# A change to a kernel

A Trainium2 kernel in raw Bass. Each change is traced through the code before it is run; then its result is given, and at the end why.

## The inputs

From the reference program:

~~~python
kernel_name = 'mk_flamingo_gated_d1_seqx_r8_e5e71d'
~~~

The reference program's inputs, by name, type and shape:

~~~text
x: float32 [32, 128, 128]
ctx_2048: float32 [32, 128, 256]
mask_BxS2_fk1: float32 [32, 128]
g_xattn: float32 [1]
g_ffn: float32 [1]
L0_xattn_W_src: float32 [256, 256]
L0_xattn_b_src: float32 [256]
L0_xattn_W_tgt: float32 [128, 128]
L0_xattn_b_tgt: float32 [128]
L0_xattn_W_out: float32 [128, 256]
L0_xattn_b_out: float32 [128]
L0_ffn_router_w: float32 [8, 128]
L0_ffn_w1: float32 [8, 128, 512]
L0_ffn_w2: float32 [8, 512, 128]
~~~

## The kernel

This version passes the check below. Parts that the changes do not touch are left out, as marked.

~~~python
from contextlib import ExitStack
import concourse.bass as bass
from concourse import mybir
F32 = mybir.dt.float32
BF16 = mybir.dt.bfloat16
U32 = mybir.dt.uint32
I32 = mybir.dt.int32
F32R = mybir.dt.float32r
ALU = mybir.AluOpType
ACT = mybir.ActivationFunctionType
AX = mybir.AxisListType
BATCH = 32
T = 128
D = 128
SRC = 256
FCH = SRC // 128
HEADS = 8
HD = D // HEADS
HALF = HEADS // 2
VPAD = 32
EXPERTS = 8
HID = 512
HCH = HID // 128
GROUP = 4
GROUPS = BATCH // GROUP
EPS = 1e-5
SCALE = float(HD) ** -0.5
MASKED = 1e30
LAG_PROJ = 4
LAG_SCORE = 5
LAG_ST = 6
LAG_PV = 7
LAG_O = 8
LAG_OUT = 3
LAG_ROUTE = 4
LAG_SEND = 5
DRAINED = GROUPS + LAG_SEND
ROW = D + 2
CAP = BATCH * T
REGION = CAP + 128
PICKS = 2 * BATCH * T
RING = 8
XRING = 4
LAG_UP = 1
LAG_DOWN = 2
SLOTS = PICKS // 128 + EXPERTS - 1
SPARE = SLOTS - PICKS // 128
NOWHERE = 1 << 20
SENDS = (range(0), range(0, 3), range(3, 6), range(6, 8))
KQ = 4
def each_step(eng, body):
    for g in range(DRAINED):
        for k in range(GROUP):
            body(g, k)
def sequence(g, k, lag):
    n = GROUP * g + (k - lag)
    if isinstance(n, int) and not 0 <= n < BATCH:
        return None
    return n
def group(g, lag):
    n = g - lag
    if isinstance(n, int) and not 0 <= n < GROUPS:
        return None
    return n
def outbox(G):
    shared = GROUPS - LAG_ROUTE
    if not isinstance(G, int) or G <= shared:
        return 0, G
    i = (G - shared) % 2
    return i, (G - shared - i) // 2 + (shared if i == 0 else 0)
def each_slot(eng, body):
    for r in range(RING):
        body(0, r)
    with eng.Fori(1, SLOTS // RING) as q:
        for r in range(RING):
            body(q, r)
    for n in range(SLOTS // RING * RING, SLOTS + LAG_DOWN):
        body(n // RING, n % RING)
def slot_of(q, r, lag):
    j = RING * q + (r - lag)
    if isinstance(j, int) and not 0 <= j < SLOTS:
        return None
    return j
def wait(eng, sem, value):
    if not isinstance(value, int) or value > 0:
        eng.wait_ge(sem, value)
def gated_cross_attention_moe(nc, x, ctxT, mask, weights, vectors, w1, w2, ident_c, tables_c,
                              integers_c, rows, picked, out):
    with ExitStack() as stack:
        def sb(name, shape, dt=F32):
            return stack.enter_context(nc.sbuf_tensor(name, shape, dt))
        def bank(name, cols=512):
            return stack.enter_context(nc.psum_tensor(name, [128, cols], F32))
        def sem(name):
            return stack.enter_context(nc.semaphore(name))
        ident = sb("ident", [128, 128])
        tables = sb("tables", [128, HEADS + SLOTS + EXPERTS + 128 + EXPERTS * EXPERTS])
        headmask = tables[:, 0:HEADS]
        iota = tables[:, HEADS:HEADS + SLOTS + EXPERTS]
        iota8 = iota[:, 0:EXPERTS]
        strict = tables[:, HEADS + SLOTS + EXPERTS:HEADS + SLOTS + EXPERTS + 128]
        below = tables[:, HEADS + SLOTS + EXPERTS + 128:].rearrange("p (a b) -> p a b", a=EXPERTS)
        integers = sb("integers", [128, PICKS // 128 + 2], I32)
        dest = integers[:, 0:PICKS // 128].rearrange("p (b k) -> p b k", k=2)
        padmeta = integers[:, PICKS // 128:]
        strict_b = sb("strict_b", [128, 128], BF16)
        ones_b = sb("ones_b", [128, 128], BF16)
        padrow = sb("padrow", [128, ROW])
        regions = sb("regions", [128, EXPERTS])
        wts = sb("wts", [128, FCH * SRC + D + 2 * D + 128 + 3])
        wsrc = wts[:, 0:FCH * SRC].rearrange("p (c o) -> p c o", c=FCH)
        wtgt = wts[:, FCH * SRC:FCH * SRC + D]
        wout = wts[:, FCH * SRC + D:FCH * SRC + 3 * D]
        router = wts[:, FCH * SRC + 3 * D:FCH * SRC + 3 * D + 128]
        bkey = wts[:, FCH * SRC + 3 * D + 128:FCH * SRC + 3 * D + 129]
        bqry = wts[:, FCH * SRC + 3 * D + 129:FCH * SRC + 3 * D + 130]
        bval = wts[:, FCH * SRC + 3 * D + 130:]
        vecs = sb("vecs", [128, D + 2])
        bout = vecs[:, 0:D]
        gates = vecs[:, D:]
        wout_g = sb("wout_g", [128, 2, D])
        bout_g = sb("bout_g", [128, D])
        tgates = sb("tgates", [128, 2])
        w1s = sb("w1s", [128, EXPERTS, HID])
        w2s = sb("w2s", [128, EXPERTS, HCH, D])
        maskbc = sb("maskbc", [128, BATCH * T])
        maskn = sb("maskn", [BATCH, T])
        pen = sb("pen", [128, BATCH * T], BF16)
        pencol = sb("pencol", [128, BATCH])
        headcol = sb("headcol", [128, HALF])
        negident = sb("negident", [128, 128], F32R)
        scratch = sb("scratch", [128, 32])
        pscratch = sb("pscratch", [128, 32])
        ascratch = sb("ascratch", [128, 2])
        minus_half = sb("minus_half", [128, GROUP])
        xs = sb("xs", [128, BATCH, D])
        ctxs = sb("ctxs", [128, GROUP, FCH, T])
        xn = sb("xn", [128, GROUP, D])
        xnT = sb("xnT", [128, 2, T])
        kT = sb("kT", [128, KQ, T])
        qT = sb("qT", [128, KQ, T])
        kblk = sb("kblk", [128, KQ, HALF, T])
        qblk = sb("qblk", [128, KQ, HALF, T])
        vals = sb("vals", [128, 4, HEADS, VPAD])
        probT = sb("probT", [128, 2, HEADS, T])
        rowmax = sb("rowmax", [128, KQ, HEADS], F32R)
        oT = sb("oT", [128, 2, T])
        rsum = sb("rsum", [128, 2, HEADS])
        on = sb("on", [128, GROUP, D])
        onT = sb("onT", [128, GROUP, T])
        st1 = sb("st1", [128, GROUP, 6])
        mv1 = sb("mv1", [128, GROUP, 2])
        ve1 = sb("ve1", [128, GROUP])
        nm1 = sb("nm1", [128, GROUP])
        rs1 = sb("rs1", [128, GROUP])
        mr1 = sb("mr1", [128, GROUP])
        st2 = sb("st2", [128, GROUP, 6])
        mv2 = sb("mv2", [128, GROUP, 2])
        ve2 = sb("ve2", [128, GROUP])
        nm2 = sb("nm2", [128, GROUP])
        rs2 = sb("rs2", [128, GROUP])
        x2n = sb("x2n", [128, GROUP, D])
        x2nT = sb("x2nT", [128, GROUP, T])
        lmax = sb("lmax", [128, GROUP])
        lcen = sb("lcen", [128, GROUP, EXPERTS])
        lexp = sb("lexp", [128, GROUP, EXPERTS])
        lsum = sb("lsum", [128, GROUP])
        linv = sb("linv", [128, GROUP])
        topp = sb("topp", [128, GROUP, 2])
        top = sb("top", [128, GROUP, 8])
        topi = sb("topi", [128, GROUP, 8], U32)
        topf = sb("topf", [128, GROUP, 8])
        tsum = sb("tsum", [128, GROUP])
        tinv = sb("tinv", [128, GROUP])
        tw = sb("tw", [128, GROUP])
        sel = sb("sel", [128, 2, GROUP, EXPERTS])
        sel_b = sb("sel_b", [128, GROUP, EXPERTS], BF16)
        before = sb("before", [128, EXPERTS], BF16)
        picks = sb("picks", [128, EXPERTS])
        place = sb("place", [128, GROUP, EXPERTS])
        placed = sb("placed", [128, 2, GROUP, EXPERTS])
        pos = sb("pos", [128, 2, GROUP])
        posi = sb("posi", [128, 2, 2, GROUP], I32)
        xr = sb("xr", [128, 2, 2, GROUP, ROW])
        total = sb("total", [128, EXPERTS])
        more = sb("more", [128, EXPERTS, BATCH])
        nslots = sb("nslots", [128, EXPERTS])
        upto = sb("upto", [128, EXPERTS, EXPERTS])
        ends = sb("ends", [128, EXPERTS])
        past = sb("past", [128, SLOTS, EXPERTS])
        gone = sb("gone", [128, SLOTS, EXPERTS])
        sexp = sb("sexp", [128, SLOTS])
        sgone = sb("sgone", [128, SLOTS])
        srow = sb("srow", [128, SLOTS])
        slot_row = sb("slot_row", [128, SLOTS], I32)
        slot_exp = sb("slot_exp", [128, SLOTS], I32)
        prow = sb("prow", [128, EXPERTS])
        pad_row = sb("pad_row", [128, EXPERTS], I32)
        xg = sb("xg", [128, RING, ROW])
        xt = sb("xt", [128, XRING, 128])
        w1c = sb("w1c", [128, 2, HID])
        yo = sb("yo", [128, RING, D])
        hid = probT[:, :, 0:HCH, :]
        yb = [half.rearrange("p (g b k d) -> p g b k d", b=GROUP, k=2, d=D)[:, g]
              for half in (w1s[:, :, :].rearrange("p e h -> p (e h)"), maskbc[:, :])
              for g in range(GROUPS // 2)]
        ps_ts = bank("ps_ts", 2 * 512)
        ps_st = bank("ps_st", 2 * 512)
        ps_score = [ps_ts[:, 0:512], ps_ts[:, 512:1024]]
        ps_xT = bank("ps_xT")
        ps_proj = bank("ps_proj")
        ps_o = bank("ps_o")
        ps_tail = bank("ps_tail")
        ps_y = [ps_proj, ps_o]
        ps_x = [ps_xT, ps_tail]
        s_ident = sem("s_ident")
        s_wts = sem("s_wts")
        s_tables = sem("s_tables")
        s_ints = sem("s_ints")
        s_mask0 = sem("s_mask0")
        s_mask = sem("s_mask")
        s_w1 = sem("s_w1")
        s_ffnw = sem("s_ffnw")
        s_x = sem("s_x")
        s_ctx = [sem(f"s_ctx{i}") for i in range(GROUP)]
        s_zero = sem("s_zero")
        s_pool0 = sem("s_pool0")
        s_gate = sem("s_gate")
        s_setup = sem("s_setup")
        s_ones = sem("s_ones")
        s_bias = sem("s_bias")
        s_pad0 = sem("s_pad0")
        s_pen = sem("s_pen")
        s_maskT = sem("s_maskT")
        s_pencol = sem("s_pencol")
        s_late = sem("s_late")
        s_st1 = sem("s_st1")
        s_nm1 = sem("s_nm1")
        s_ln1 = sem("s_ln1")
        s_rs1 = sem("s_rs1")
        s_mr1 = sem("s_mr1")
        s_xn = sem("s_xn")
        s_xb = sem("s_xb")
        s_xT = sem("s_xT")
        s_xnT = sem("s_xnT")
        s_proj = sem("s_proj")
        s_k = sem("s_k")
        s_q = sem("s_q")
        s_v = sem("s_v")
        s_xo = sem("s_xo")
        s_kblk = sem("s_kblk")
        s_qblk = sem("s_qblk")
        s_sc = sem("s_sc")
        s_max = sem("s_max")
        s_st = sem("s_st")
# ... lines 256 to 291 left out
        f_settled = sem("f_settled")
        s_yb = [sem(f"s_yb{i}") for i in range(GROUPS)]
        s_y1 = sem("s_y1")
        s_y2 = sem("s_y2")
        s_out = sem("s_out")
        ROUTE = 23
        SELECTED = 18
        STATS = 2 * GROUP
        POS = 5
        SEND = 16 * 2 * GROUP
        PLAN = 16
        PAD_ROWS = 3
# ... lines 304 to 308 left out
        ROWS = (slice(0, 64), slice(64, 128))
        def flat(ap):
            return ap.rearrange("p a b -> p (a b)")
        def heads(ap):
            return ap.rearrange("p (h s) -> p h s", h=HALF)
        def seqs(ap):
            return ap.rearrange("p (b s) -> p b s", b=GROUP)
        def experts_of(engine, first, count):
            at = (slot_exp[0:1, first:first + count] if isinstance(first, int)
                  else slot_exp[0:1, bass.ds(first, count)])
            _, values = nc.values_load_multi_w_load_instructions(
                at, engines=[engine], min_val=0, max_val=EXPERTS - 1,
                skip_runtime_bounds_check_because="the plan takes the minimum with the last expert")
            return [bass.ds(v, 1) for v in values]
        block = stack.enter_context(nc.Block())
        @block.sync
        def _(sp):
            def row_of(at, highest):
                return nc.values_load(
                    at, engines=[mybir.EngineType.SP], min_val=0, max_val=highest,
                    skip_runtime_bounds_check_because="no expert has more than CAP rows, and no "
                    "slot past an expert's last one starts behind SPARE slots of zeros")
# ... lines 331 to 364 left out
            loads(2, experts=True)
            with sp.Fori(3, GROUPS - 1) as g:
                loads(g)
            loads(GROUPS - 1, more=False)
            for e in range(EXPERTS):
                sp.dma_start(w2s[:, e, :, :], w2[e, :, :].rearrange("(c p) d -> p c d", p=128)
                             ).then_inc(s_ffnw, 16)
            sp.wait_ge(s_pad0, 2)
            sp.dma_start(rows[EXPERTS * REGION:EXPERTS * REGION + 128 * SPARE, :]
                         .rearrange("(i p) c -> p i c", p=128),
                         padrow[:, :].unsqueeze(1).broadcast_to([128, SPARE, ROW])).then_inc(s_pads, 16)
            sp.wait_ge(s_plan, PAD_ROWS)
            for e in range(EXPERTS):
                r = row_of(pad_row[0:1, e:e + 1], EXPERTS * REGION - 128)
                sp.dma_start(rows[bass.ds(r, 128), :], padrow[:, :]).then_inc(s_pads, 16)
            sp.wait_ge(s_plan, PLAN)
            first = [row_of(slot_row[0:1, r:r + 1], (EXPERTS + 1) * REGION - 128) for r in range(RING)]
            sp.wait_ge(s_pads, 16 * (1 + EXPERTS))
            for i, used in (outbox(GROUPS - 2), outbox(GROUPS - 1)):
                sp.wait_ge(s_send[i], SEND * (used + 1))
            for r in range(RING):
                sp.dma_start(xg[:, r, :], rows[bass.ds(first[r], 128), :]).then_inc(f_load[r], 16)
            def load(j, r):
                at = row_of(slot_row[0:1, j:j + 1] if isinstance(j, int)
                            else slot_row[0:1, bass.ds(j, 1)], (EXPERTS + 1) * REGION - 128)
                sp.wait_ge(f_send[r], 2 * (j - r))
                sp.dma_start(xg[:, r, :], rows[bass.ds(at, 128), :]).then_inc(f_load[r], 16)
            with sp.Fori(1, SLOTS // RING) as q:
                for r in range(RING):
                    load(RING * q + r, r)
            for j in range(SLOTS // RING * RING, SLOTS):
                load(j, j % RING)
            for r in range(RING):
                sp.wait_ge(f_send[r], 16 * len(range(r, SLOTS, RING)))
            for G in range(GROUPS):
                sp.dma_start(yb[G], picked_v[:, GROUP * G:GROUP * (G + 1), :, :]).then_inc(s_yb[G], 16)
            sp.wait_ge(s_out, 16 * GROUPS)
        @block.gpsimd
        def _(pool):
            nc.gpsimd.memset(minus_half[:, :], -0.5).then_inc(s_zero, 1)
            nc.gpsimd.memset(vals[:, :, :, :], 0.0).then_inc(s_zero, 1)
            pool.wait_ge(s_zero, 2)
            nc.gpsimd.memset(vals[:, :, :, HD:HD + 1], 1.0).then_inc(s_pool0, 1)
            def step(g, k):
                G = group(g, 0)
                if k == 1 and G is not None:
                    pool.wait_ge(s_ln1, G + 1)
                    wait(pool, s_xn, GROUP * G)
                    nc.gpsimd.tensor_tensor(rs1[:, :], ve1[:, :], minus_half[:, :],
                                            ALU.pow).then_inc(s_rs1, 1)
                    pool.wait_ge(s_rs1, G + 1)
                    pool.wait_ge(s_nm1, G + 1)
                    nc.gpsimd.tensor_tensor(mr1[:, :], nm1[:, :], rs1[:, :], ALU.mult).then_inc(s_mr1, 1)
                G = group(g, LAG_OUT)
                if k == 2 and G is not None:
                    pool.wait_ge(s_ln2, G + 1)
                    wait(pool, s_x2n, GROUP * G)
                    nc.gpsimd.tensor_tensor(rs2[:, :], ve2[:, :], minus_half[:, :],
                                            ALU.pow).then_inc(s_rs2, 1)
                n = sequence(g, k, LAG_PROJ)
                if n is not None:
                    r = (k - LAG_PROJ) % KQ
                    if isinstance(n, int) and n == 0:
                        pool.wait_ge(s_late, 2)
                    pool.wait_ge(s_k, n + 1)
                    wait(pool, s_sc, n - 3)
                    nc.gpsimd.tensor_tensor(
                        kblk[:, r, :, :], kT[:, r, :].unsqueeze(1).broadcast_to([128, HALF, T]),
                        headcol[:, :].unsqueeze(2).broadcast_to([128, HALF, T]), ALU.mult).then_inc(s_kblk, 1)
                    pool.wait_ge(s_q, n + 1)
                    wait(pool, s_st, n - 3)
                    nc.gpsimd.tensor_tensor(
                        qblk[:, r, :, :], qT[:, r, :].unsqueeze(1).broadcast_to([128, HALF, T]),
                        headcol[:, :].unsqueeze(2).broadcast_to([128, HALF, T]), ALU.mult).then_inc(s_qblk, 1)
                G = group(g, 1)
                if k == 0 and G is not None:
                    if isinstance(G, int) and G == 0:
                        pool.wait_ge(s_mask0, 16)
                    wait(pool, s_mask, 16 * (G - 1))
                    cols = bass.ds(GROUP * T * G, GROUP * T)
                    nc.gpsimd.tensor_scalar(pen[:, cols], maskbc[:, cols], -1.0, MASKED,
                                            ALU.add, ALU.mult).then_inc(s_pen, 1)
                G = group(g, LAG_SEND)
                if SENDS[k] and G is not None:
                    i = outbox(G)[0]
                    pool.wait_ge(s_pos, POS * G + POS)
                    pool.wait_ge(s_rt, ROUTE * G + ROUTE)
                    pool.wait_ge(s_xr, 2 * G + 2)
                    settled()
                    for t in SENDS[k]:
                        pick, b = divmod(t, GROUP)
                        nc.gpsimd.indirect_dma_start(
                            out=rows, out_offset=bass.IndirectOffsetOnAxis(
                                ap=posi[:, i, pick, b:b + 1], axis=0),
                            in_=xr[:, i, pick, b, :], in_offset=None).then_inc(s_send[i], 16)
                G = group(g, 0)
                if k == 3 and G is not None:
                    if isinstance(g, int) and g == 0:
                        pool.wait_ge(s_setup, 3)
                        pool.wait_ge(s_tables, 32)
                    pool.wait_ge(s_xn, GROUP * G + GROUP)
                    nc.gpsimd.tensor_tensor(
                        xs[:, bass.ds(GROUP * G, GROUP), :], xs[:, bass.ds(GROUP * G, GROUP), :],
                        bout_g[:, :].unsqueeze(1).broadcast_to([128, GROUP, D]),
                        ALU.add).then_inc(s_xb, 1)
            bound = pool.to_reg(PICKS - 1)
            carriers = []
            def settled():
                carriers.append(None)
                c = len(carriers) % 32
                return nc.gpsimd.tensor_tensor(pscratch[0:1, c:c + 1], minus_half[0:1, 0:1],
                                               minus_half[0:1, 0:1], ALU.add)
            each_step(pool, step)
            def send(j, r):
                pool.wait_ge(f_y, j + 1)
                wait(pool, f_settled, j)
                settled().then_inc(f_settled, 1)
                nc.gpsimd.indirect_dma_start(
                    out=picked, out_offset=bass.IndirectOffsetOnAxis(
                        ap=xg[:, r, D + 1:D + 2].bitcast(I32), axis=0),
                    in_=yo[:, r, :], in_offset=None, bounds_check=bound,
                    oob_is_err=False).then_inc(f_send[r], 16)
            for r in range(RING):
                send(r, r)
            with pool.Fori(1, SLOTS // RING) as q:
                for r in range(RING):
                    send(RING * q + r, r)
            for j in range(SLOTS // RING * RING, SLOTS):
                send(j, j % RING)
        @block.scalar
        def _(act):
            act.wait_ge(s_wts, 32)
            nc.scalar.activation(tgates[:, :], gates, ACT.Tanh).then_inc(s_gate, 1)
            def normalise(G, seqs_of):
                for b in seqs_of:
                    nc.scalar.activation(
                        xn[:, b, :], xs[:, bass.ds(GROUP * G + b, 1), :].rearrange("p o d -> p (o d)"),
                        ACT.Identity, bias=mr1[:, b:b + 1], scale=rs1[:, b:b + 1]).then_inc(s_xn, 1)
            def step(g, k):
                n = sequence(g, k, LAG_PROJ)
                if n is not None:
                    act.wait_ge(s_xT, n + 1)
                    wait(act, s_proj, n - 1)
                    nc.scalar.activation(xnT[:, (k - LAG_PROJ) % 2, :], ps_xT[:, 0:T],
                                         ACT.Copy).then_inc(s_xnT, 1)
                n = sequence(g, k, LAG_ST)
                if n is not None:
                    r = (k - LAG_ST) % 2
                    if isinstance(n, int) and n == 0:
                        act.wait_ge(s_pencol, 1)
                    act.wait_ge(s_st, n + 1)
                    wait(act, s_pv, n - 1)
                    nc.scalar.activation(
                        probT[:, r, :, :].rearrange("p (i a) t -> p i (a t)", a=2),
                        ps_st[:, :].rearrange("p (i c) -> p i c", c=2 * T), ACT.Exp, scale=SCALE,
                        bias=pencol[:, bass.ds(n, 1)]).then_inc(s_exp, 1)
                G = group(g, LAG_OUT)
                if k == 0 and G is not None:
                    act.wait_ge(s_onTp, G + 1)
                    wait(act, s_oproj, G)
                    nc.scalar.activation(flat(onT[:, :, :]), ps_tail[:, :], ACT.Copy).then_inc(s_onT, 1)
                n = sequence(g, k, LAG_PROJ)
                if n is not None:
                    act.wait_ge(s_proj, n + 1)
                    wait(act, s_st, n - 3)
                    nc.scalar.activation(kT[:, (k - LAG_PROJ) % KQ, :], ps_proj[:, 0:T], ACT.Identity,
                                         bias=bkey).then_inc(s_k, 1)
                    wait(act, s_pv, n - 3)
                    nc.scalar.activation(
                        vals[:, (k - LAG_PROJ) % 4, :, 0:HD],
                        ps_proj[:, 2 * T:3 * T].rearrange("p (h c) -> p h c", c=HD),
                        ACT.Copy).then_inc(s_v, 1)
                G = group(g, LAG_ROUTE)
                if k == 0 and G is not None:
                    act.wait_ge(s_x2Tp, G + 1)
                    wait(act, s_lg, G)
                    nc.scalar.activation(flat(x2nT[:, :, :]), ps_tail[:, :],
                                         ACT.Copy).then_inc(s_x2nT, 1)
                n = sequence(g, k, LAG_PV)
                if n is not None:
                    act.wait_ge(s_pv, n + 1)
                    wait(act, s_o, n)
                    nc.scalar.activation(flat(oT[:, :, :]), ps_o[:, 0:2 * T], ACT.Copy).then_inc(s_oT, 1)
                G = group(g, LAG_ROUTE)
                if k == 2 and G is not None:
                    act.wait_ge(s_rt, ROUTE * G + 2)
                    nc.scalar.activation(flat(lexp[:, :, :]), flat(lcen[:, :, :]),
                                         ACT.Exp).then_inc(s_lexp, 1)
                G = group(g, LAG_ROUTE)
                if k == 3 and G is not None:
                    box, used = outbox(G)
                    wait(act, s_send[box], SEND * used)
                    for i in range(2):
                        nc.scalar.activation(xr[:, box, i, :, 0:D], x2n[:, :, :],
                                             ACT.Copy).then_inc(s_xr, 1)
                G = group(g, 0)
                if k == 2 and G is not None:
                    act.wait_ge(s_mr1, G + 1)
                    wait(act, s_xT, GROUP * (G - 1) + 3)
                    normalise(G, range(3))
                if k == 3 and G is not None:
                    wait(act, s_xT, GROUP * G)
                    normalise(G, range(3, GROUP))
            each_step(act, step)
            nc.scalar.activation(ascratch[:, :], tgates[:, :], ACT.Gelu)
            def work(q, r):
                j = slot_of(q, r, 0)
                if j is not None:
                    act.wait_ge(f_xT, j + 1)
                    wait(act, f_up, j - XRING + 1)
                    nc.scalar.activation(xt[:, r % XRING, :], ps_x[r % 2][:, 0:128],
                                         ACT.Copy).then_inc(f_xt, 1)
                j = slot_of(q, r, LAG_UP)
                if j is not None:
                    i = (r - LAG_UP) % 2
                    act.wait_ge(f_up, j + 1)
                    wait(act, f_down, j - 1)
                    nc.scalar.activation(hid[:, i, :, :], heads(ps_score[i][:, :]),
                                         ACT.Gelu).then_inc(f_gelu, 1)
            each_slot(act, work)
            for G in range(GROUPS):
                act.wait_ge(s_y2, G + 1)
                act.dma_start(out_v[:, GROUP * G:GROUP * (G + 1), :],
                              xs[:, GROUP * G:GROUP * (G + 1), :]).then_inc(s_out, 16)
        @block.vector
        def _(dve):
            carriers = []
            def settled():
                carriers.append(None)
                c = len(carriers) % 32
                nc.vector.memset(scratch[:, c:c + 1], 0.0)
            def statistics(G, s, st, mv, ve, nm, done, used):
                wait(dve, used, GROUP * G)
                settled()
                for b in range(GROUP):
                    nc.vector.bn_stats(st[:, b, :], xs[:, bass.ds(GROUP * G + b, 1), :]
                                       .rearrange("p o d -> p (o d)")).then_inc(s, 1)
                dve.wait_ge(s, STATS * G + GROUP)
                settled()
                for b in range(GROUP):
                    nc.vector.bn_aggr(mv[:, b, :], st[:, b, :]).then_inc(s, 1)
                dve.wait_ge(s, STATS * G + STATS)
                nc.vector.tensor_scalar(nm[:, :], mv[:, :, 0], -1.0, None, ALU.mult).then_inc(done[0], 1)
                nc.vector.tensor_scalar(ve[:, :], mv[:, :, 1], EPS, None, ALU.add).then_inc(done[1], 1)
            def early_setup():
                dve.wait_ge(s_gate, 1)
                nc.vector.tensor_scalar(flat(wout_g[:, :, :]), wout, tgates[:, 0:1], None,
                                        ALU.mult).then_inc(s_setup, 1)
                nc.vector.tensor_scalar(bout_g[:, :], bout, tgates[:, 0:1], None,
                                        ALU.mult).then_inc(s_setup, 1)
                dve.wait_ge(s_tables, 32)
                dve.wait_ge(s_ident, 16)
                nc.vector.memset(ones_b[:, :], 1.0).then_inc(s_ones, 1)
                nc.vector.tensor_reduce(headcol[:, :], headmask.rearrange("p (i a) -> p a i", a=HALF), AX.X,
                                        ALU.add).then_inc(s_late, 1)
                nc.vector.tensor_scalar(negident[:, :], ident[:, :], -1.0, None, ALU.mult).then_inc(s_late, 1)
                dve.wait_ge(s_maskT, 1)
                nc.vector.tensor_scalar(pencol[:, :], ps_tail[:, D:D + BATCH], -1.0, MASKED,
                                        ALU.add, ALU.mult).then_inc(s_pencol, 1)
                dve.wait_ge(s_bias, 1)
                dve.wait_ge(s_setup, 2)
                nc.vector.tensor_tensor(bout_g[:, :], bout_g[:, :], ps_tail[:, 0:D],
                                        ALU.add).then_inc(s_setup, 1)
            def late_setup():
                nc.vector.memset(padrow[:, 0:D], 0.0).then_inc(s_pad0, 1)
                nc.vector.memset(before[:, :], 0.0).then_inc(s_late, 1)
                nc.vector.memset(rsum[:, :, :], 1.0).then_inc(s_late, 1)
                dve.wait_ge(s_tables, 32)
                dve.wait_ge(s_ints, 16)
                nc.vector.tensor_copy(padrow[:, D:ROW].bitcast(I32), padmeta).then_inc(s_pad0, 1)
                nc.vector.tensor_copy(strict_b[:, :], strict).then_inc(s_late, 1)
                nc.vector.tensor_scalar(regions[:, :], iota8, float(REGION), None, ALU.mult).then_inc(s_late, 1)
                dve.wait_ge(s_late, 6)
                settled()
            def routing(G):
                at = [0]
                def then(ins):
                    at[0] += 1
                    ins.then_inc(s_rt, 1)
                def done(count):
                    dve.wait_ge(s_rt, ROUTE * G + count)
                def per_expert(ap):
                    return ap.unsqueeze(2).broadcast_to([128, GROUP, EXPERTS])
                def first():
                    logits = seqs(ps_tail[:, :])[:, :, 0:EXPERTS]
                    dve.wait_ge(s_lg, G + 1)
                    then(nc.vector.tensor_reduce(lmax[:, :], logits, AX.X, ALU.max))
                    done(1)
                    then(nc.vector.tensor_tensor(lcen[:, :, :], logits, per_expert(lmax[:, :]),
                                                 ALU.subtract))
                    dve.wait_ge(s_lexp, G + 1)
                    settled()
                    for b in range(GROUP):
                        then(nc.vector.max(top[:, b, :], lexp[:, b, :]))
                    then(nc.vector.tensor_reduce(lsum[:, :], lexp[:, :, :], AX.X, ALU.add))
                    done(6)
                    settled()
                    for b in range(GROUP):
                        then(nc.vector.max_index(topi[:, b, :], top[:, b, :], lexp[:, b, :]))
                    done(7)
                    then(nc.vector.reciprocal(linv[:, :], lsum[:, :]))
                    done(11)
                    then(nc.vector.tensor_copy(topf[:, :, :], topi[:, :, :]))
                    done(12)
                    then(nc.vector.tensor_tensor(topp[:, :, :], top[:, :, 0:2],
                                                 linv[:, :].unsqueeze(2).broadcast_to([128, GROUP, 2]),
                                                 ALU.mult))
                def second():
                    assert at[0] == 14
                    experts = iota8.unsqueeze(1).broadcast_to([128, GROUP, EXPERTS])
                    done(14)
                    wait(dve, s_pos, POS * G)
                    for i in range(2):
                        then(nc.vector.tensor_tensor(sel[:, i, :, :], experts, per_expert(topf[:, :, i]),
                                                     ALU.is_equal))
                    then(nc.vector.scalar_tensor_tensor(tsum[:, :], topp[:, :, 0], 1e-9, topp[:, :, 1],
                                                        ALU.add, ALU.add))
                    done(16)
                    then(nc.vector.tensor_tensor(sel_b[:, :, :], sel[:, 0, :, :], sel[:, 1, :, :],
                                                 ALU.add))
                    assert at[0] == SELECTED
                def third():
                    done(17)
                    then(nc.vector.reciprocal(tinv[:, :], tsum[:, :]))
                    done(18)
                    then(nc.vector.tensor_reduce(picks[:, :], sel_b[:, :, :].rearrange("p b e -> p e b"),
                                                 AX.X, ALU.add))
                    done(19)
                    then(nc.vector.tensor_scalar(tw[:, :], tinv[:, :], tgates[:, 1:2], None, ALU.mult))
                    done(21)
                    assert at[0] == 21
                return first, second, third
            def label(G):
                box, used = outbox(G)
                wait(dve, s_send[box], SEND * used)
                nc.vector.tensor_copy(
                    xr[:, box, :, :, D + 1].bitcast(I32),
                    dest[:, bass.ds(GROUP * G, GROUP), :].rearrange("p b k -> p k b")).then_inc(s_rt, 1)
                dve.wait_ge(s_rt, ROUTE * G + 21)
                nc.vector.tensor_tensor(
                    xr[:, box, :, :, D].rearrange("p k b -> p b k"), topp[:, :, :],
                    tw[:, :].unsqueeze(2).broadcast_to([128, GROUP, 2]), ALU.mult).then_inc(s_rt, 1)
                dve.wait_ge(s_rt, ROUTE * G + ROUTE)
            def place_picks(G):
                dve.wait_ge(s_rank, G + 1)
                nc.vector.tensor_tensor(
                    place[:, :, :], ps_tail[:, 0:GROUP * EXPERTS].rearrange("p (b e) -> p b e", b=GROUP),
                    regions[:, :].unsqueeze(1).broadcast_to([128, GROUP, EXPERTS]),
                    ALU.add).then_inc(s_pos, 1)
            def position(G):
                dve.wait_ge(s_pos, POS * G + 1)
                nc.vector.tensor_tensor(
                    placed[:, :, :, :], sel[:, :, :, :],
                    place[:, :, :].unsqueeze(1).broadcast_to([128, 2, GROUP, EXPERTS]),
                    ALU.mult).then_inc(s_pos, 1)
                nc.vector.tensor_tensor(before[:, :], before[:, :], picks[:, :], ALU.add).then_inc(s_pos, 1)
                dve.wait_ge(s_pos, POS * G + 2)
                nc.vector.tensor_reduce(pos[:, :, :], placed[:, :, :, :], AX.X, ALU.add).then_inc(s_pos, 1)
                box, used = outbox(G)
                wait(dve, s_send[box], SEND * used)
                dve.wait_ge(s_pos, POS * G + 4)
                nc.vector.tensor_copy(posi[:, box, :, :], pos[:, :, :]).then_inc(s_pos, 1)
            def plan():
                at = [0]
                def then(ins):
                    at[0] += 1
                    ins.then_inc(s_plan, 1)
                    dve.wait_ge(s_plan, at[0])
                dve.wait_ge(s_total, 1)
                then(nc.vector.tensor_copy(total[:, :], ps_tail[:, 0:EXPERTS]))
                then(nc.vector.tensor_tensor(prow[:, :], total[:, :], regions[:, :], ALU.add))
                then(nc.vector.tensor_copy(pad_row[:, :], prow[:, :]))
                then(nc.vector.tensor_scalar(srow[:, 0:BATCH], iota[:, 0:BATCH], 128.0, None, ALU.mult))
                then(nc.vector.tensor_tensor(
                    more[:, :, :], total[:, :].unsqueeze(2).broadcast_to([128, EXPERTS, BATCH]),
# ... lines 740 to 761 left out
            def step(g, k):
                G = group(g, LAG_SEND)
# ... lines 764 to 774 left out
                if n is not None:
# ... lines 776 to 782 left out
                    nc.vector.tensor_tensor(
                        on[:, (k - LAG_O) % GROUP, :].rearrange("p (h c) -> p h c", c=HD),
                        o3[:, :, 0:HD], rsum[:, r, :].unsqueeze(2).broadcast_to([128, HEADS, HD]),
                        ALU.mult).then_inc(s_on, 1)
                if k == 3 and group(g, LAG_ROUTE) is not None:
                    parts[1]()
                if k == 3 and group(g, LAG_ROUTE) is not None:
                    parts[2]()
                n = sequence(g, k, LAG_PROJ)
                if n is not None:
                    cols = bass.ds(n * T, T)
                    if isinstance(n, int) and n == 0:
                        dve.wait_ge(s_mask0, 16)
                    if k == 0:
# ... lines 797 to 805 left out
                G = group(g, LAG_SEND)
# ... lines 807 to 809 left out
                G = group(g, LAG_OUT)
# ... lines 811 to 820 left out
                G = group(g, 0)
# ... lines 822 to 824 left out
                G = group(g, LAG_OUT)
# ... lines 826 to 832 left out
                G = group(g, LAG_ROUTE)
                if k == 2 and G is not None:
                    parts[:] = routing(G)
                    parts[0]()
                if isinstance(g, int) and (g, k) == (0, 1):
                    early_setup()
                if isinstance(g, int) and (g, k) == (1, 0):
                    late_setup()
            each_step(dve, step)
# ... lines 842 to 844 left out
            def work(q, r):
                j = slot_of(q, r, 0)
                if r == 0 and j is not None:
                    first = RING * q
                    count = min(RING, SLOTS - first) if isinstance(q, int) else RING
                    turn["experts"] = experts_of(mybir.EngineType.DVE, first, count)
                if j is not None:
# ... lines 852 to 862 left out
            each_slot(dve, work)
            for G in range(GROUPS):
                x4 = xs[:, GROUP * G:GROUP * (G + 1), :]
                dve.wait_ge(s_yb[G], 16)
# ... lines 867 to 870 left out
        def _(pe):
# ... lines 872 to 878 left out
            def step(g, k):
# ... lines 880 to 900 left out
                if n is not None:
                    r = (k - LAG_SCORE) % KQ
                    pe.wait_ge(s_kblk, n + 1)
                    pe.wait_ge(s_q, n + 1)
                    if isinstance(n, int) and n == 0:
                        pe.wait_ge(s_ones, 1)
                    wait(pe, s_pen, g - (LAG_SCORE - k + GROUP - 1) // GROUP + 1)
# ... lines 908 to 918 left out
                G = group(g, LAG_OUT)
# ... lines 920 to 947 left out
                G = group(g, LAG_ROUTE)
                if k == 0 and G is not None:
                    pe.wait_ge(s_x2n, GROUP * G + GROUP)
                    pe.wait_ge(s_onT, min(G + 2, GROUPS) if isinstance(G, int) else G + 2)
                    wait(pe, s_pos, POS * (G - 1) + 1)
                    for b in range(GROUP):
                        last = nc.tensor.transpose(ps_tail[:, b * T:(b + 1) * T], x2n[:, b, :], ident[:, :])
                    last.then_inc(s_x2Tp, 1)
                G = group(g, LAG_OUT)
# ... lines 957 to 963 left out
                G = group(g, LAG_ROUTE)
                if k == 2 and G is not None:
                    pe.wait_ge(s_x2nT, G + 1)
                    wait(pe, s_x2, min(G + 2, GROUPS) if isinstance(G, int) else G + 2)
                    wait(pe, s_pos, POS * (G - 1) + 1)
                    for b in range(GROUP):
# ... lines 970 to 973 left out
                if n is not None:
                    r = (k - LAG_PV) % 2
                    if isinstance(n, int) and n == 0:
                        pe.wait_ge(s_pool0, 1)
                    pe.wait_ge(s_exp, n + 1)
# ... lines 979 to 986 left out
                G = group(g, LAG_ROUTE)
                if k == 3 and G is not None:
                    pe.wait_ge(s_rt, ROUTE * G + SELECTED)
                    if isinstance(G, int) and G == 0:
                        pe.wait_ge(s_late, 6)
                    nc.tensor.matmul(ps_tail[:, 0:GROUP * EXPERTS], strict_b[:, :], flat(sel_b[:, :, :]),
# ... lines 993 to 1002 left out
            each_step(pe, step)
            pe.wait_ge(s_pos, POS * GROUPS)
            nc.tensor.matmul(ps_tail[:, 0:EXPERTS], ones_b[:, :], before[:, :], start=True,
                             stop=True).then_inc(s_total, 1)
# ... lines 1007 to 1009 left out
            def work(q, r):
                if r == 0:
                    first = RING * q - LAG_DOWN if not isinstance(q, int) or q > 0 else 0
                    count = RING - LAG_UP + LAG_DOWN
                    if isinstance(q, int):
                        count = min(RING * q + RING - LAG_UP, SLOTS) - first
                    turn["experts"] = experts_of(mybir.EngineType.PE, first, count)
                    turn["first"] = 0 if isinstance(q, int) and q == 0 else -LAG_DOWN
                def expert(lag):
                    return turn["experts"][r - lag - turn["first"]]
                j = slot_of(q, r, 0)
                if j is not None:
# ... lines 1022 to 1048 left out
def kernel(x, ctx_2048, mask_BxS2_fk1, g_xattn, g_ffn, L0_xattn_W_src, L0_xattn_b_src,
# ... lines 1050 to 1058 left out
    def chunks(a):
        return np.concatenate([a[:128], a[128:]], axis=1)
    dest = np.arange(PICKS, dtype=np.int32).reshape(BATCH, T, 2).transpose(1, 0, 2).reshape(T, -1)
    arrays = {
# ... lines 1063 to 1071 left out
        "tables_c": np.concatenate([
            np.kron(np.eye(HEADS), np.ones((HD, 1))), np.tile(np.arange(SLOTS + EXPERTS), (128, 1)),
            np.triu(np.ones((128, 128)), 1),
            np.tile(np.tril(np.ones((EXPERTS, EXPERTS))).reshape(1, -1), (128, 1))],
            axis=1).astype(np.float32),
        "integers_c": np.concatenate([dest, np.tile(np.array([0, NOWHERE], np.int32), (128, 1))], axis=1),
# ... lines 1078 to 1080 left out
    args = {k: nc.dram_tensor(k, a.shape, mybir.dt.from_np(a.dtype), kind="ExternalInput").ap()
            for k, a in arrays.items()}
    out = nc.dram_tensor("out", [BATCH, T, D], F32, kind="ExternalOutput").ap()
    rows = nc.dram_tensor("rows", [(EXPERTS + 1) * REGION, ROW], F32, kind="Internal").ap()
    picked = nc.dram_tensor("picked", [PICKS, D], F32, kind="Internal").ap()
    gated_cross_attention_moe(nc, out=out, rows=rows, picked=picked, **args)
    r = run_bass_kernel_spmd(nc, [arrays], core_ids=[0])
    return r.results[0]["out"]
~~~

## The check

Each version is built for the chip and then run in the instruction-level simulator with its race detector on. The run must end, and the outputs must be finite and agree with the reference within bounds. A version can fail by a data race, a semaphore race, a deadlock, NaN or inf, wrong values, a read of memory that it has not written, or a refusal by the build. The simulator fills memory that was never written with NaN and refuses most reads of bytes that still belong to an earlier tile.

## Change 1, to the kernel above

~~~diff
--- before.py
+++ after.py
@@ -551,7 +551,7 @@
                     nc.scalar.activation(flat(lexp[:, :, :]), flat(lcen[:, :, :]),
                                          ACT.Exp).then_inc(s_lexp, 1)
                 G = group(g, LAG_ROUTE)
-                if k == 3 and G is not None:
+                if k == 1 and G is not None:
                     box, used = outbox(G)
                     wait(act, s_send[box], SEND * used)
                     for i in range(2):
~~~

### Trace

1. The diff has one hunk, in the `@block.scalar` `step`. The guard `if k == 3 and G is not None:` with `G = group(g, LAG_ROUTE)` becomes `k == 1`. The block contains `wait(act, s_send[box], SEND * used)` and two ACT copies of `x2n[:, :, :]` into `xr[:, box, i, :, 0:D]`, each adding 1 to `s_xr`. No shape, index, bank or count changes. Only the place in the ACT queue moves, two k-steps earlier.

2. Is `x2n` complete when it is read at k == 1? At k == 0 of the same g, PE runs `pe.wait_ge(s_x2n, GROUP * G + GROUP)`, then the four transposes, the last with `.then_inc(s_x2Tp, 1)`. ACT at k == 0 runs `act.wait_ge(s_x2Tp, G + 1)` before its `x2nT` copy. ACT is a strict FIFO per the Trainium skill (TensorE page), so the k == 1 copies start behind that wait. For G = 0 (g = 4) PE waits for 4 and ACT for 1. The read is ordered after the writes by `act.wait_ge(s_x2Tp, G + 1)`.

3. Does the earlier read upset the next overwrite of `x2n`? The writer of `x2n` is in left-out lines, so its waits are not visible. The count on `s_xr` stays 2 per group, and the read only moves forward in the queue. Any printed later ACT signal, such as `s_lexp` at k == 2, now follows the copies in the queue rather than preceding them. Nothing here shows a new overlap.

4. What does the `s_send` wait ask for? `GROUPS = 32 // 4 = 8` and `shared = 8 - 4 = 4`, so G <= 4 gives `outbox(G) = (0, G)`. `SEND = 16 * 2 * 4 = 128`. For g = 4, G = 0, the value is 0 and `wait` emits nothing. For g = 5, G = 1, ACT waits for `s_send[0] >= 128`, that is, all eight sends of group 0.

5. When are group 0's sends issued? Pool uses `group(g, LAG_SEND)` with lag 5, so group 0 goes out at g = 5. `SENDS = (range(0), range(0, 3), range(3, 6), range(6, 8))` gives three sends at (5,1), three at (5,2), two at (5,3). Each adds 16, so the semaphore reaches 48, then 96, then 128. ACT formerly waited at (5,3) and now waits at (5,1), while the sends that complete the count lie at Pool (5,2) and (5,3).

6. Can Pool reach (5,2) and (5,3) without ACT? At Pool (5,1), n = 20 + (1 - 4) = 17, and `pool.wait_ge(s_k, n + 1)` needs 18. ACT's `s_k` increment for n = 17 stands in its step (5,1) before the moved block, so 18 can be met. `pool.wait_ge(s_xr, 2 * G + 2)` needs 2 for group 0, supplied by ACT at (4,1). The other waits at this point rest on DVE and PE. At best Pool issues t = 0, 1, 2 and `s_send[0]` becomes 48.

7. At Pool (5,2), n = 20 - 2 = 18, and `pool.wait_ge(s_k, n + 1)` needs 19. This stands in `step` before the `SENDS[k]` block. The 19th `s_k` comes from `nc.scalar.activation(kT[...], ps_proj[:, 0:T], ACT.Identity, bias=bkey).then_inc(s_k, 1)` in ACT step (5,2), behind the moved wait at (5,1). ACT needs 128 from Pool (5,2) and (5,3); Pool needs 19 from ACT (5,2).

8. Could something else break the circle? `s_k` means n + 1 for sequence n, and its printed producer is that single ACT instruction. The value 128 is exactly eight sends of 16, and group 1's sends come at g = 6, behind the same Pool wait. `each_step` is a plain nested loop in program order on both engines, so no queue jumps the wait. Even if Pool lags or runs ahead, it cannot pass `s_k >= 19`. The circle closes on every schedule.

9. At the original place, ACT (5,3) followed its own (5,2) and the `s_k` increment for n = 19 in (5,3), so Pool at (5,3), needing 20, could finish the sends. That agrees with a passing kernel. Later trips such as g = 8, G = 4 would repeat the circle (Pool (8,2) has n = 30, still below 32), but g = 5 is met first.

10. Ranking: the reads and writes at g = 4 are ordered as in step 2, and columns 0:D of `xr` are disjoint from the label columns D and D + 1. No printed access yields an earlier race. The certain fault is the cycle at g = 5: ACT holds at `s_send[0] >= 128` with at most 48 arrived, and Pool holds at `s_k >= 19` with 18. The run is forecast to stop there with engines waiting on each other.

Verdict before the run: it deadlocks (chance of passing: 2 in 100).

### Result

The version deadlocked.

~~~text
DeadlockException: Deadlock detected!
simulate(): machine quiescent with 7 timeline(s) still parked — deadlock:
  Core 0: ACT waits for PL, PL waits for ACT.
  The program has branches, so an instruction said to be still to come may never run.
  Core 0: ACT is stuck at I-1508 (Activation, kernel.py:558): s_send0 (Sem166) is 48 and must be >= 128. PL I-726 (DMACopy, kernel.py:456) would add 16, but comes 7 instructions after I-715, where PL is stuck; 44 more instructions would add to it.
  Core 0: PL is stuck at I-715 (EventSemaphore, just before kernel.py:431): s_k (Sem134) is 18 and must be >= 19. ACT I-1518 (Activation, kernel.py:530) would add 1, but comes 7 instructions after I-1508, where ACT is stuck; 13 more instructions would add to it.
  Core 0: PE is stuck at I-4455 (EventSemaphore, just before kernel.py:940): s_xnT (Sem132) is 18 and must be >= 19. ACT I-1512 (Activation, kernel.py:508) would add 1, but comes 3 instructions after I-1508, where ACT is stuck; 13 more instructions would add to it.
  Core 0: DVE is stuck at I-2450 (EventSemaphore, just before kernel.py:800): s_v (Sem136) is 18 and must be >= 19. ACT I-1520 (Activation, kernel.py:533) would add 1, but comes 8 instructions after I-1508, where ACT is stuck; 13 more instructions would add to it.
  Core 0: SP is stuck at I-6390 (FusedRegOps, just before kernel.py:356): s_proj (Sem133) is 18 and must be >= 19. PE I-4461 (Matmult, kernel.py:946) would add 1, but comes 6 instructions after I-4455, where PE is stuck; 13 more instructions would add to it.
~~~

## Trying a fix

Steps 5 to 7 of the trace found this circle: ACT parks on `s_send0` at 48 of 128, Pool on `s_k` at 18 of 19. PE, DVE and SP are parked behind them. A repair can let group 1's copies start without group 0's sends. `xr` and `posi` already have two boxes, but `outbox` gives groups 0 to 4 only box 0.

~~~diff
--- before.py
+++ after.py
@@ -64,9 +64,5 @@
     return n
 def outbox(G):
-    shared = GROUPS - LAG_ROUTE
-    if not isinstance(G, int) or G <= shared:
-        return 0, G
-    i = (G - shared) % 2
-    return i, (G - shared - i) // 2 + (shared if i == 0 else 0)
+    return G % 2, G // 2
 def each_slot(eng, body):
     for r in range(RING):
~~~

Group 1 now fills box 1 with no wait. Group 2, at ACT (6,1), needs 128 on `s_send[0]`, completed by sends Pool issues by (5,3), which need nothing from ACT (6,1). Each box serves four groups, so SP waits for 512 on both. Group G + 2's sends follow the waits through `s_xr`, `s_pos` and `s_rt`. The remaining risk is a left-out line that relies on the old split or passes a group number that is not an integer. Chance of passing: 88 in 100.

The patched version passed the check.

The run confirms that with two boxes from the start the circle is gone and that no fault behind it stops the check; the patched version was not run on a chip. The patch cures the fault and keeps the copies at k == 1. It removes order and adds none: a group now waits for the sends of the group two before it. It gives up the old rule of box 0 alone up to group 4. The printed lines show no other place to mend.

## Why change 1 failed

The deciding rule is in the code: each queue stops at a wait whose producer lies behind the other queue's wait. Before the change ACT, for groups 1 to 4, waited for the previous group's sends at k == 3, after the `s_k` increments that Pool's steps of that g need, so Pool could finish them. A chip would hang too: the Trainium skill's page on debugging hangs names unsatisfiable semaphore waits as a cause (not run).

The trace in hindsight. The forecast was right. Step 7 decided it, with the numbers from steps 4 to 6. Step 6 has one false sentence: not all the other waits at Pool (5,1) rest on DVE and PE. `wait(pool, s_xn, GROUP * G)` there asks for 20, and `s_xn` is raised by ACT. ACT reaches 20 in its step (4,3), before the moved wait at (5,1), so the forecast is not affected. Steps 4, 5 and 7 hold, and so does the count of 48 in step 6.

Step 9's repeat at g = 8 recounts correctly: the old `outbox(4)` asks for 512, which includes group 3, sent at g = 8, and Pool's n = 30 needs 31. It was not run.

Step 3 left the writer of `x2n` open because its lines are left out. The deadlocked run does not settle that; the patched version ran without a reported race there, in the simulator only.

To carry over. When a semaphore wait moves earlier in one engine's loop body, list the steps in which the other engine produces the awaited count, and check whether any of them first waits, directly or through a third engine, on a signal the moved wait now precedes. Include how the buffer choice sets the count: here one box gave a distance of one group, two alternating boxes a distance of two.
